# A change to a kernel

A Trainium2 kernel in raw Bass. Each change is traced through the code before it is run; then its result is given, and at the end why.

## The inputs

From the reference program:

~~~python
kernel_name = 'mk_macaron_d2_jaxref_r8_8c9dd1'
~~~

The reference program's inputs, by name, type and shape:

~~~text
L0_attn_x: float32 [4, 512, 128]
L0_attn_W_qkv: float32 [128, 3072]
L0_attn_RF: float32 [16, 64, 64]
L0_attn_W_out: float32 [1024, 128]
L0_attn_b_out: float32 [128]
L0_ffn_w_gate: float32 [16, 128]
L0_ffn_w1_e: float32 [16, 64, 128]
L0_ffn_w3_e: float32 [16, 64, 128]
L0_ffn_w2_e: float32 [16, 128, 64]
L0_ffn_w1_s: float32 [128, 128]
L0_ffn_w3_s: float32 [128, 128]
L0_ffn_w2_s: float32 [128, 128]
L1_attn_w_qkv: float32 [128, 3072]
L1_attn_w_o: float32 [1024, 128]
L1_attn_log_p: float32 [16, 1, 1]
L1_attn_log_a: float32 [16, 1, 1]
L1_attn_w1: float32 [32, 32]
L1_attn_b1: float32 [32]
L1_attn_w2: float32 [32, 16]
L1_attn_b2: float32 [16]
L1_ffn_Wg: float32 [128, 512]
L1_ffn_bg: float32 [512]
L1_ffn_Wu: float32 [128, 512]
L1_ffn_bu: float32 [512]
L1_ffn_Wd: float32 [512, 128]
L1_ffn_bd: float32 [128]
L1_ffn_Wq: float32 [128, 512]
L1_ffn_keys: float32 [4, 64, 2, 64]
L1_ffn_down_embed: float32 [512, 128]
L1_ffn_up_embed: float32 [512, 128]
~~~

## The kernel

This version passes the check below. Parts that the changes do not touch are left out, as marked.

~~~python
from contextlib import ExitStack
from concourse import bass, mybir
F32 = mybir.dt.float32
F16 = mybir.dt.float16
BF16 = mybir.dt.bfloat16
ALU = mybir.AluOpType
ACT = mybir.ActivationFunctionType
AX_X = mybir.AxisListType.X
class Lane:
    def __init__(self, sem):
        self.sem = sem
        self.items = []
        self.n = 0
    def add(self, fn, after=(), mark=True):
        self.items.append((fn, tuple(after), mark))
        if mark:
            self.n += 1
        return (self.sem, self.n)
    def issue(self, eng):
        seen = {}
        for fn, after, mark in self.items:
            for sem, value in after:
                if seen.get(sem.name, 0) < value:
                    eng.wait_ge(sem, value)
                    seen[sem.name] = value
            ins = fn(eng)
            if mark:
                ins.then_inc(self.sem, 1)
class Slot:
    def __init__(self, ap):
        self.ap = ap
        self.free = []
    def take(self):
        waits, self.free = self.free, []
        return waits
class Ring:
    def __init__(self, slots):
        self.slots = slots
        self.i = 0
    def next(self):
        s = self.slots[self.i % len(self.slots)]
        self.i += 1
        return s
def build(nc, t, out):
    with ExitStack() as ctx:
        def sb(name, shape, dt=F32):
            return ctx.enter_context(nc.sbuf_tensor(name, shape, dt))
        def sem(name):
            return ctx.enter_context(nc.semaphore(name))
        pe, act, dve, pool, sp = (Lane(sem(n)) for n in ("s_pe", "s_act", "s_dve", "s_pool", "s_sp"))
        PS = [Slot(ctx.enter_context(nc.psum_tensor(f"ps{i}", [128, 512], F32))) for i in range(8)]
# ... lines 52 to 54 left out
        idf = sb("idf", [128, 128])
# ... lines 56 to 60 left out
        def half(a, n):
            return park[:, a:a + n // 2].bitcast(F16)
# ... lines 63 to 66 left out
        parked = nc.dram_tensor("parked", (128, 3072), F32, kind="Internal").ap()
# ... lines 68 to 84 left out
        def r0(n, dt=F32):
            nonlocal o
            w = n if dt == F32 else n // 2
            v = reg0[:, o:o + w]
            o += w
            return v if dt == F32 else v.bitcast(dt)
# ... lines 91 to 100 left out
        NW = 24608
        work = sb("work", [128, NW])
        def wk(a, n, dt=F32):
            assert a + n <= NW
            v = work[:, a:a + n]
            return v if dt == F32 else v.bitcast(dt)
        ctb = wk(23000, 1024, BF16)[0:48, :]
        def mm(o_, l, r, start, stop, after=(), mark=False):
            return pe.add(lambda e: e.matmul(o_, l, r, start=start, stop=stop), after, mark)
        def tp(o_, i_, ident, after=(), mark=False):
            return pe.add(lambda e: e.transpose(o_, i_, ident), after, mark)
        def af(o_, i_, f, after=(), **kw):
            return act.add(lambda e: e.activation(o_, i_, f, **kw), after)
        def tt(lane, o_, a, b, op, after=()):
            return lane.add(lambda e: e.tensor_tensor(o_, a, b, op), after)
        def ts(lane, o_, a, s1, s2, op0, op1=None, after=()):
            if op1 is None:
                return lane.add(lambda e: e.tensor_scalar(o_, a, s1, None, op0), after)
            return lane.add(lambda e: e.tensor_scalar(o_, a, s1, s2, op0, op1), after)
        def stt(o_, a, s, b, op0, op1, after=(), **kw):
            return dve.add(lambda e: e.scalar_tensor_tensor(out=o_, in0=a, scalar=s, in1=b, op0=op0, op1=op1, **kw),
                           after)
        def cp(lane, o_, i_, after=()):
            return lane.add(lambda e: e.tensor_copy(o_, i_), after)
        def red(o_, i_, op, after=()):
            return dve.add(lambda e: e.tensor_reduce(o_, i_, AX_X, op), after)
        def ms(lane, o_, v, after=()):
            return lane.add(lambda e: e.memset(o_, v), after)
        loads = {}
        def load(key, dst, src, after=(), lane=sp):
            if key not in loads:
                loads[key] = [sem(f"l_{key}"), 0]
            s = loads[key]
            s[1] += 16
            sm = s[0]
            lane.add(lambda e: e.dma_start(dst, src).then_inc(sm, 16), after, False)
        def got(key):
            return (loads[key][0], loads[key][1])
# ... lines 139 to 183 left out
        k_idf = got("id")
        k_sel = cp(dve, sel.rearrange("p b n -> p (b n)"), wk(23000, 1024)[0:48, :], [got("cst")])
        def split(hi, lo, src, after, lane):
            a = af(hi, src, ACT.Copy, after)
            return tt(lane, lo, src, hi, ALU.subtract, [a, *after])
        k_gate = split(wg_h, wg_l, s_gate, [got("w13")], dve)
        k_w13 = split(w13_h, w13_l, s_w13, [got("w13")], dve)
        k_wv = split(wv_h, wv_l, s_wv, [got("a0")], pool)
        k_gu = split(wgu_h, wgu_l, s_gu, [got("f1")], pool)
        k_de = split(de_h, de_l, s_de, [got("f1")], pool)
        def fold(dst_h, dst_l, lefts, rights, n, after, ring):
            done = []
            for q in range(n):
# ... lines 197 to 201 left out
                h, l = dst_h[:, 512 * q:512 * q + 512], dst_l[:, 512 * q:512 * q + 512]
                a = af(h, bk.ap[:, :], ACT.Copy, [m])
                d = tt(dve, l, bk.ap[:, :], h, ALU.subtract, [a, m])
                bk.free = [d]
                done.append(d)
            return done[-1]
        mv = small[:, 0:32].rearrange("p (t s) -> p t s", s=2)
        rs = small[:, 32:96].rearrange("p (k t) -> p k t", t=16)
        bst = small[:, 96:192].rearrange("p (t s) -> p t s", s=6)
        XH = [Slot(park[:, 3072 + 512 * i:3584 + 512 * i]) for i in range(2)]
        xh_ring = Ring(XH)
        EPS = 1e-5
        behind = []
        def tick(n=1):
            for _ in range(n):
                if behind and next(behind[0], behind) is behind:
                    behind.pop(0)
        def layernorm(c, ready, xt_wait, xs, bk):
            r = slice(4 * c, 4 * c + 4)
# ... lines 221 to 243 left out
            for j in range(4):
                m = tp(bk.ap[:, 128 * j:128 * j + 128], xv[:, j, :], idf[:, :], [h, k_idf, *w], j == 3)
            xs.free = [m]
            s_ = slice(512 * c, 512 * c + 512)
            a = af(xth[:, s_], bk.ap[:, :], ACT.Copy, [m, *xt_wait])
            d = tt(dve, xtl[:, s_], bk.ap[:, :], xth[:, s_], ALU.subtract, [a, m, *xt_wait])
            bk.free = [d]
            yield
            return d
        def run(gen):
            while True:
                try:
                    next(gen)
                except StopIteration as end:
                    return end.value
        def norm_only(c, ready, xt_wait, xs, bk):
            d = yield from layernorm(c, ready, xt_wait, xs, bk)
            return (d,)
        def proj_t(o_, wh, wl, c, after, mark=True):
            s_ = slice(512 * c, 512 * c + 512)
            mm(o_, wh, xth[:, s_], True, False, after)
            mm(o_, wh, xtl[:, s_], False, False)
            return mm(o_, wl, xth[:, s_], False, True, mark=mark)
        def proj_n(o_, wh, wl, i, after, mark=True):
            s_ = slice(128 * i, 128 * i + 128)
            mm(o_, xth[:, s_], wh, True, False, after)
            mm(o_, xth[:, s_], wl, False, False)
            return mm(o_, xtl[:, s_], wh, False, True, mark=mark)
# ... lines 272 to 274 left out
        def spread(src, tiles, after, bk):
# ... lines 276 to 284 left out
            for q in range(len(tiles) // 4):
                w = bk.take()
                v = bk.ap[0:48, 0:256].bitcast(BF16)
                for j in range(4):
                    i = tiles[4 * q + j]
                    m = tp(v[:, 128 * j:128 * j + 128], spl[:, i, :, :].rearrange("p k e -> p (k e)"), idb[:, :],
                           [b, k_idb, *w], j == 3)
                s_ = slice(128 * tiles[4 * q], 128 * tiles[4 * q] + 512)
                d = cp(dve, ctb[:, s_], v, [m, *ct_free])
                bk.free = [d]
                done.append(d)
            ct_free = []
            return done
        G = wk(24024, 400)
        S = G[:, 0:64].rearrange("p (t e) -> p t e", t=4)
# ... lines 300 to 310 left out
        def norm_and_route(c, ready, xt_wait, xs, bk):
# ... lines 312 to 315 left out
            for i in range(4):
                m = proj_n(bk.ap[:, 16 * i:16 * i + 16], wg_h, wg_l, 4 * c + i, [xt, k_gate, *w], i == 3)
            z = af(G[:, 0:64], bk.ap[:, 0:64], ACT.Sigmoid, [m, *gate_free, *work_free])
            bk.free = [z]
            yield
# ... lines 321 to 327 left out
            f = tt(dve, g1, g1, g2, ALU.add, [c_, f])
            other = g1.unsqueeze(2).to_broadcast([128, 4, 4, 4])
            own = g1.unsqueeze(3).to_broadcast([128, 4, 4, 4])
            yield
            a = tt(dve, q1, other, own, ALU.is_gt, [f])
            b = tt(dve, q2, other, own, ALU.is_equal, [f])
            trb = tri[:, :, :].unsqueeze(1).to_broadcast([128, 4, 4, 4])
            b = tt(dve, q2, q2, trb, ALU.mult, [b, got("cst")])
            yield
            b = tt(dve, q1, q1, q2, ALU.add, [a, b])
            b = red(g2, q1, ALU.add, [b])
            b = ts(dve, g2, g2, 1.5, None, ALU.is_lt, after=[b])
            al = g2.unsqueeze(3).to_broadcast([128, 4, 4, 4])
            yield
            a = tt(dve, q1, S4, al, ALU.mult, [b])
            b = ts(dve, g3, g2, -1.0, None, ALU.add, after=[b])
            am = g3.unsqueeze(3).to_broadcast([128, 4, 4, 4])
            a = tt(dve, q1, q1, am, ALU.add, [a, b])
            yield
            for i in range(4):
                b = dve.add(lambda e, i=i: e.max(m8[:, i, :], q1f[:, i, :]), [a])
            yield
            thr = m8[:, :, 3:4].to_broadcast([128, 4, 16])
            b = tt(dve, q2f, q1f, thr, ALU.is_ge, [b])
            b = tt(dve, q2f, q2f, S, ALU.mult, [b])
# ... lines 353 to 355 left out
            a = dve.add(lambda e: e.reciprocal(w1_, w1_), [a])
            a = tt(dve, q2f, q2f, w1_.unsqueeze(2).to_broadcast([128, 4, 16]), ALU.mult, [a, b])
            yield
            ct = yield from spread(q2f, list(range(4 * c, 4 * c + 4)), [a], bk)
            gate_free = ct
            return xt, ct[0]
        def ffn0(prep, after):
            nonlocal ct_free
            H = [Slot(wk(4608 * i, 4608).rearrange("p (b n) -> p b n", b=9)) for i in range(2)]
            SG = Ring([Slot(wk(9216 + 512 * i, 512)) for i in range(3)])
            HU = Ring([Slot(wk(10752 + 512 * i, 512)) for i in range(3)])
            gr, ur, cr = Ring([PS[0], PS[1]]), Ring([PS[2], PS[3]]), Ring([PS[4], PS[5]])
            x_done = []
            def up(c):
                xt, ct = prep(c)
                hs = H[c % 2]
                hw = hs.take()
                done = []
                for b_ in range(9):
                    g_, u_ = gr.next(), ur.next()
                    mg = proj_t(g_.ap[:, :], w13_h[:, 128 * b_:128 * b_ + 128], w13_l[:, 128 * b_:128 * b_ + 128], c,
                                [xt, k_w13, *g_.take()])
                    n = 1152 + 128 * b_
                    mu = proj_t(u_.ap[:, :], w13_h[:, n:n + 128], w13_l[:, n:n + 128], c, u_.take())
                    sg = SG.next()
                    z = af(sg.ap, g_.ap[:, :], ACT.Silu, [mg, *sg.take(), *work_free])
                    g_.free = [z]
                    if b_ == 8:
                        f = tt(dve, hs.ap[:, b_, :], sg.ap, u_.ap[:, :], ALU.mult, [z, mu, *hw, *work_free])
                        sg.free = [f]
                        u_.free = [f]
                    else:
                        k_ = cr.next()
                        mc = mm(k_.ap[:, :], sel[:, b_, :], ctb[:, 512 * c:512 * c + 512], True, True,
                                [ct, k_sel, *k_.take()], True)
                        hu = HU.next()
                        y = tt(dve, hu.ap, sg.ap, u_.ap[:, :], ALU.mult, [z, mu, *hu.take(), *work_free])
                        sg.free = [y]
                        u_.free = [y]
                        f = tt(dve, hs.ap[:, b_, :], hu.ap, k_.ap[:, :], ALU.mult, [y, mc, *hw])
                        hu.free = [f]
                        k_.free = [f]
                    done.append(f)
                    tick(3)
                return done[-1]
            def down(c, h_done):
                bk = PS[6]
                w = bk.take()
                for j in range(4):
                    for b_ in range(9):
                        m = mm(bk.ap[:, 128 * j:128 * j + 128], H[c % 2].ap[:, b_, 128 * j:128 * j + 128], w2[:, b_, :],
                               b_ == 0, b_ == 8, [h_done, got("w2"), *w], j == 3 and b_ == 8)
                H[c % 2].free = [m]
                xv = x[:, 4 * c:4 * c + 4, :].rearrange("p t d -> p (t d)")
                f = stt(xv, bk.ap[:, :], 0.5, xv, ALU.mult, ALU.add, [m])
                bk.free = [f]
                x_done.append([f])
                after(c, [f], [m], xh_ring.next(), PS[7])
                return m
# ... lines 415 to 421 left out
        def attn0(prep, after):
            nonlocal ct_free
            PK = wk(0, 4096).rearrange("p (t n) -> p t n", t=4)
            VV = wk(4096, 4096).rearrange("p (t n) -> p t n", t=4)
            PQ = wk(8192, 4096).rearrange("p (b n) -> p b n", b=8)
            KVT = wk(12288, 1024).rearrange("p (b n) -> p b n", b=8)
            KW = wk(13312, 1024).rearrange("p (b n) -> p b n", b=8)
            KS = wk(14336, 16).rearrange("p (b n) -> p b n", b=8)
            NR = wk(14352, 64).rearrange("p (t e) -> p t e", t=4)
            z1 = ms(dve, KVT, 0.0, work_free)
            z1 = ms(dve, KS, 0.0, work_free)
            x_done = []
            ring = Ring([PS[0], PS[1], PS[2], PS[3]])
            kw_free, kv_free, pk_free, pq_free, nr_free, ks_free = [], [z1], [], [], [], [z1]
            for c in range(4):
                ev, evp = [], []
                xt = prep(c)[0]
                for j in range(4):
                    for n in range(2):
                        s_ = slice(512 * n, 512 * n + 512)
                        bk = ring.next()
                        m = proj_n(bk.ap[:, :], wkr_h[:, s_], wkr_l[:, s_], 4 * c + j, [xt, k_fold0, *bk.take()])
                        a = af(PK[:, j, s_], bk.ap[:, :], ACT.Relu, [m, *pk_free, *work_free])
                        bk.free = [a]
                        bk = ring.next()
                        m = proj_n(bk.ap[:, :], wv_h[:, s_], wv_l[:, s_], 4 * c + j, [k_wv, *bk.take()])
                        b = cp(dve, VV[:, j, s_], bk.ap[:, :], [m, *pk_free, *work_free])
                        bk.free = [b]
                        tick(2)
                        ev, evp = [a], [b]
                pq = []
                for p in range(8):
# ... lines 454 to 456 left out
                    if p % 2:
                        a = af(PQ[:, p, :], bk.ap[:, :], ACT.Relu, [m, *pq_free, *work_free])
                    else:
                        a = ts(dve, PQ[:, p, :], bk.ap[:, :], 0.0, None, ALU.max, after=[m, *pq_free, *work_free])
                    bk.free = [a]
                    pq.append(a)
                kb = PS[5]
                w = kb.take()
                for p in range(8):
                    for j in range(4):
                        m = mm(kb.ap[:, p:p + 1], PK[:, j, 128 * p:128 * p + 128], ones[:, 0:1], j == 0, j == 3,
                               [*ev, k_ones, *w], p == 7 and j == 3)
                a = cp(dve, KS[0:64, :, 0], kb.ap[0:64, 0:8], [m, *ks_free])
                ks = cp(dve, KS[64:128, :, 1], kb.ap[64:128, 0:8], [m, *ks_free])
                kb.free = [ks]
                kd = []
                for q in range(2):
                    bk = PS[6 + q]
                    w = bk.take()
                    for u in range(4):
                        p = 4 * q + u
                        for j in range(4):
                            m = mm(bk.ap[:, 128 * u:128 * u + 128], VV[:, j, 128 * p:128 * p + 128],
                                   PK[:, j, 128 * p:128 * p + 128], j == 0, j == 3, [*ev, *evp, *w], u == 3 and j == 3)
                    bv = bk.ap[:, :].rearrange("p (b n) -> p b n", b=4)
                    a = cp(dve, KVT[0:64, 4 * q:4 * q + 4, 0:64], bv[0:64, :, 0:64], [m, *kv_free])
                    b = cp(dve, KVT[64:128, 4 * q:4 * q + 4, 64:128], bv[64:128, :, 64:128], [m, *kv_free])
                    bk.free = [b]
                    kd.append(b)
                pk_free = [m]
                nb = PS[4]
                w = nb.take()
                for j in range(4):
                    for p in range(8):
                        m = mm(nb.ap[:, 16 * j + 2 * p:16 * j + 2 * p + 2], PQ[:, p, 128 * j:128 * j + 128], KS[:, p, :],
                               True, True, [pq[6], pq[7], ks, *w], j == 3 and p == 7)
                ks_free = [m]
                NRf = NR.rearrange("p t e -> p (t e)")
# ... lines 495 to 497 left out
                kw = []
                for q in range(2):
                    bk = PS[6 + q]
                    w = bk.take()
                    for u in range(4):
                        p = 4 * q + u
                        m = mm(bk.ap[:, 128 * u:128 * u + 128], KVT[:, p, :], wout[:, p, :], True, True,
                               [kd[q], got("a0"), *w], u == 3)
                    b = af(KW[:, 4 * q:4 * q + 4, :].rearrange("p b n -> p (b n)"), bk.ap[:, :], ACT.Copy,
                           [m, *kw_free])
                    bk.free = [b]
                    kw.append(b)
                kv_free = [m]
                ct = run(spread(NR, list(range(4 * c, 4 * c + 4)), [a], PS[5]))
                nr_free = [ct[0]]
                for p in range(8):
                    bk = ring.next()
                    m = mm(bk.ap[:, :], sel[:, p, :], ctb[:, 512 * c:512 * c + 512], True, True,
                           [ct[0], *bk.take()], True)
                    b = tt(dve, PQ[:, p, :], PQ[:, p, :], bk.ap[:, :], ALU.mult, [m, pq[p]])
                    bk.free = [b]
                ct_free = [m]
                bk = PS[4]
                w = bk.take()
                for j in range(4):
                    o_ = bk.ap[:, 128 * j:128 * j + 128]
                    mm(o_, ones[0:1, :], rows[0:1, 0:128], True, False, [got("f1"), *w])
                    for p in range(8):
                        m = mm(o_, PQ[:, p, 128 * j:128 * j + 128], KW[:, p, :], False, p == 7, [b, *kw],
                               j == 3 and p == 7)
                pq_free = [m]
                kw_free = [m]
                xv = x[:, 4 * c:4 * c + 4, :].rearrange("p t d -> p (t d)")
                f = tt(dve, xv, bk.ap[:, :], xv, ALU.add, [m])
                bk.free = [f]
                x_done.append([f])
                after(c, [f], [m], xh_ring.next(), PS[7])
            return x_done, [m, f]
        def ffn1(prep, after):
            PT = wk(0, 8192).rearrange("p (b n) -> p b n", b=4)
            HF = Slot(wk(8192, 4096).rearrange("p (b n) -> p b n", b=8))
            SG = Ring([Slot(wk(12288 + 512 * i, 512)) for i in range(2)])
            SM = Ring([Slot(wk(13312 + 512 * i, 512)) for i in range(2)])
            DD = Ring([Slot(wk(14336 + 2048 * i, 2048)) for i in range(2)])
            EE = Ring([Slot(wk(18432 + 512 * i, 512)) for i in range(8)])
            DG = Ring([Slot(wk(22528 + 512 * i, 512)) for i in range(2)])
            TK = Ring([Slot(wk(23552 + 416 * i, 416)) for i in range(2)])
            sr, tr = Ring([PS[4]]), Ring([PS[2], PS[3]])
            ptd = []
            pend = []
            def rank(i):
                xt = prep(i // 4)[0]
                bk = sr.next()
                m = proj_n(bk.ap[:, :], wk_h[:, :], wk_l[:, :], i, [xt, k_fold1, *bk.take()])
                sm = SM.next()
                a = af(sm.ap, bk.ap[:, :], ACT.Copy, [m, *sm.take(), *work_free])
                bk.free = [a]
                sv = sm.ap.rearrange("p (s h k) -> p s h k", s=2, h=4)
                tk = TK.next()
                w = [*tk.take(), *work_free]
                top = tk.ap[:, 0:64].rearrange("p (s h k) -> p s h k", s=2, h=4)
                cb = tk.ap[:, 64:320].rearrange("p (h a b) -> p h a b", h=4, a=8)
                cbf = tk.ap[:, 64:320].rearrange("p (h n) -> p h n", h=4)
                v8 = tk.ap[:, 320:352].rearrange("p (h k) -> p h k", h=4)
                e8 = tk.ap[:, 352:384].rearrange("p (h k) -> p h k", h=4)
                nm, zz, rz = (tk.ap[:, 384 + 4 * j:388 + 4 * j] for j in range(3))
                dd = DD.next()
                Dv = dd.ap.rearrange("p (h x y) -> p h x y", h=4, x=8)
                xb = sv[:, 0, :, 0:8].unsqueeze(3).to_broadcast([128, 4, 8, 64])
                yb = sv[:, 1, :, :].unsqueeze(2).to_broadcast([128, 4, 8, 64])
                dw = [a, *dd.take(), *work_free]
                dh = [tt(pool, Dv[:, h_], xb[:, h_], yb[:, h_], ALU.add, dw) for h_ in range(4)]
                for s_ in range(2):
                    for h_ in range(4):
                        b = dve.add(lambda e, s_=s_, h_=h_: e.max(top[:, s_, h_, :], sv[:, s_, h_, :]), [a, *w])
                sm.free = [b, dh[3]]
                b = tt(dve, cb, top[:, 0].unsqueeze(3).to_broadcast([128, 4, 8, 8]),
                       top[:, 1].unsqueeze(2).to_broadcast([128, 4, 8, 8]), ALU.add, [b])
                for h_ in range(4):
                    b = dve.add(lambda e, h_=h_: e.max(v8[:, h_, :], cbf[:, h_, :]), [b])
                n_ = ts(dve, nm, v8[:, :, 0], -1.0, None, ALU.mult, after=[b])
                b = tt(dve, e8, v8, nm.unsqueeze(2).to_broadcast([128, 4, 8]), ALU.add, [n_])
                z = af(tk.ap[:, 352:384], tk.ap[:, 352:384], ACT.Exp, [b])
                es = []
                for h_ in range(4):
                    ee = EE.next()
                    y = af(ee.ap, dd.ap[:, 512 * h_:512 * h_ + 512], ACT.Exp, [dh[h_], n_, *ee.take(), *work_free],
                           bias=nm[:, h_:h_ + 1])
                    es.append((ee, y))
                return i, tk, dd, es, z
            def weigh(i, tk, dd, es, z):
                v8 = tk.ap[:, 320:352].rearrange("p (h k) -> p h k", h=4)
                e8 = tk.ap[:, 352:384].rearrange("p (h k) -> p h k", h=4)
                zz, rz, sh = (tk.ap[:, 388 + 4 * j:392 + 4 * j] for j in range(3))
                acc = tk.ap[:, 400:401]
                b = red(zz, e8, ALU.add, [z])
                rz_ = dve.add(lambda e: e.reciprocal(rz, zz), [b])
                dg = DG.next()
                dgv = dg.ap.rearrange("p (h n) -> p h n", h=4)
                g_ = tt(pool, dgv, idf[:, :].unsqueeze(1).to_broadcast([128, 4, 128]),
                        rz.unsqueeze(2).to_broadcast([128, 4, 128]), ALU.mult, [rz_, k_idf, *dg.take(), *work_free])
                for h_ in range(4):
                    ee, y = es[h_]
                    f = stt(ee.ap, dd.ap[:, 512 * h_:512 * h_ + 512], v8[:, h_, 7:8], ee.ap, ALU.is_ge, ALU.mult,
                            [y], accum_out=sh[:, h_:h_ + 1])
                dd.free = [f]
                f = tt(dve, sh, sh, rz, ALU.mult, [f, rz_])
                f = red(acc, sh, ALU.add, [f])
                f = ts(dve, acc, acc, -1.0, 4.0, ALU.mult, ALU.add, after=[f])
                last = es[0][0].ap[:, 511:512]
                f = stt(last, acc, zz[:, 0:1], last, ALU.mult, ALU.add, [f])
                tk.free = [f, g_]
                bk = tr.next()
                w = bk.take()
                for q in range(4):
                    for h_ in range(4):
                        m = mm(bk.ap[:, 128 * q:128 * q + 128], es[h_][0].ap[:, 128 * q:128 * q + 128], dgv[:, h_, :],
                               h_ == 0, h_ == 3, [f, g_, *w], q == 3 and h_ == 3)
                for ee, y in es:
                    ee.free = [m]
                dg.free = [m]
                a = af(PT[:, :, 128 * i:128 * i + 128], bk.ap[:, :].rearrange("p (b n) -> p b n", b=4), ACT.Copy,
                       [m, *work_free])
                bk.free = [a]
                ptd.append(a)
                return g_
            gr, ur = Ring([PS[0], PS[1]]), Ring([PS[5]])
            x_done = []
            def up(c):
                xt = prep(c)[0]
                hs = HF
                hw = [*hs.take(), *work_free]
                for b_ in range(4):
                    g_, u_ = gr.next(), ur.next()
                    n = 128 * b_
                    mg = proj_t(g_.ap[:, :], wgu_h[:, n:n + 128], wgu_l[:, n:n + 128], c, [xt, k_gu, *g_.take()])
                    mu = proj_t(u_.ap[:, :], wgu_h[:, 512 + n:640 + n], wgu_l[:, 512 + n:640 + n], c, u_.take())
                    sg = SG.next()
                    z = af(sg.ap, g_.ap[:, :], ACT.Silu, [mg, got("f1"), *sg.take(), *work_free],
                           bias=bgu[:, b_:b_ + 1])
                    g_.free = [z]
                    f = stt(hs.ap[:, b_, :], u_.ap[:, :], bgu[:, 4 + b_:5 + b_], sg.ap, ALU.add, ALU.mult,
                            [z, mu, *hw])
                    sg.free = [f]
                    u_.free = [f]
                for b_ in range(4):
                    g_ = gr.next()
                    n = 128 * b_
                    mg = proj_t(g_.ap[:, :], de_h[:, n:n + 128], de_l[:, n:n + 128], c, [k_de, *g_.take()])
                    sg = SG.next()
                    z = af(sg.ap, g_.ap[:, :], ACT.Silu, [mg, *sg.take(), *work_free])
                    g_.free = [z]
                    f = tt(dve, hs.ap[:, 4 + b_, :], PT[:, b_, 512 * c:512 * c + 512], sg.ap, ALU.mult,
                           [z, ptd[4 * c + 3], *hw])
                    sg.free = [f]
                return f
            def down(c, h_done):
                bk = PS[6]
                w = bk.take()
                for j in range(4):
                    o_ = bk.ap[:, 128 * j:128 * j + 128]
                    mm(o_, ones[0:1, :], rows[0:1, 128:256], True, False, [got("f1"), k_ones, *w])
                    for b_ in range(8):
                        m = mm(o_, HF.ap[:, b_, 128 * j:128 * j + 128], wdue[:, b_, :], False, b_ == 7,
                               [h_done, k_fold1], j == 3 and b_ == 7)
                HF.free = [m]
                xv = x[:, 4 * c:4 * c + 4, :].rearrange("p t d -> p (t d)")
                f = stt(xv, bk.ap[:, :], 0.5, xv, ALU.mult, ALU.add, [m])
                bk.free = [f]
                x_done.append([f])
                after(c, [f], [m], xh_ring.next(), PS[7])
                return m
            for c in range(4):
                for j in range(4):
                    pend.append(rank(4 * c + j))
                    tick(2)
                    if len(pend) > 1:
                        g_ = weigh(*pend.pop(0))
                    tick(2)
                    if j == 1 and c:
                        m = down(c - 1, hd)
                g_ = weigh(*pend.pop(0))
                hd = up(c)
            m = down(3, hd)
            return x_done, [m, x_done[-1][0], g_]
        def tables1(w):
            w = [*w, got("a1"), got("dst")]
            kt, dn, w1d, w1k = (scr[:, a:b] for a, b in ((0, 640), (640, 1152), (1152, 1280), (1280, 1408)))
            z = af(pa[:, 0:2], pa[:, 0:2], ACT.Exp, w)
            z = af(pab[:, :, :], pab[:, :, :], ACT.Exp, w)
            z = af(pa[:, 0:2], pa[:, 0:2], ACT.Ln, [z], bias=1.0)
            z = af(pab[:, :, :], pab[:, :, :], ACT.Ln, [z], bias=1.0)
            a = af(kt, kt, ACT.Ln, [z, *w], scale=pa[:, 1:2], bias=1.0)
            n0 = ts(dve, pa[:, 2:3], pa[:, 0:1], -1.0, None, ALU.mult, after=[z])
            n1 = ts(dve, pab[:, 0, :], pab[:, 0, :], -1.0, None, ALU.mult, after=[z])
            k1 = ts(dve, kt, kt, pa[:, 2:3], None, ALU.mult, after=[a, n0])
            d = tt(dve, w1k[0:64, :], w1k[0:64, :], w1d[0:64, :], ALU.subtract, w)
            h = af(ws_h[:, :], w1d, ACT.Copy, w)
            e = tt(dve, ws_l[:, :], w1d, ws_h[:, :], ALU.subtract, [h])
            done = [e]
            for bk, r in ((PS[4], slice(0, 512)), (PS[6], slice(512, 640))):
                v = bk.ap[:, 0:r.stop - r.start]
                m = mm(v, w1k[0:64, :], kt[0:64, r], True, True, [d, k1, *bk.take()], True)
                h = af(ct_h[:, r], v, ACT.Copy, [m])
                e = tt(dve, ct_l[:, r], v, ct_h[:, r], ALU.subtract, [h, m])
                bk.free = [e]
                done.append(e)
            bk = PS[5]
            m = mm(bk.ap[:, 0:1], w1d[64:128, :], b2r[64:128, :], True, True, [*w, *bk.take()], True)
            e = tt(dve, b1c[:, :], b1c[:, :], bk.ap[:, 0:1], ALU.subtract, [m])
            bk.free = [e]
            done.append(e)
            for h in range(16):
                a = af(kn[:, h, :], dn, ACT.Ln, [z, *w, *reg0_free], scale=pab[:, 1, h:h + 1], bias=1.0)
                k2 = ts(pool, kn[:, h, :], kn[:, h, :], pab[:, 0, h:h + 1], b2b[:, h:h + 1], ALU.mult, ALU.add,
                        [a, n1])
            return [*done, k2]
        def attn1(xt, x_ready, after):
            xt = [xt(c)[0] for c in range(4)]
            FA = wk(0, 8192)
            QH, QL, KH, KL = (wk(8192 + 2048 * i, 2048, F16).rearrange("p (b n) -> p b n", b=8) for i in range(4))
            vx = scr[:, :].bitcast(F16).rearrange("p (i s h d) -> p i s h d", i=2, s=2, h=16)
            VX = [(vx[:, i, 0], vx[:, i, 1]) for i in range(2)]
            VX += [tuple(wk(16384 + 1040 * i + 520 * j, 520, F16).rearrange("p (h d) -> p h d", h=16)
                         for j in range(2)) for i in range(2)]
            TB = Ring([Slot(wk(18464 + 256 * i, 256, F16)) for i in range(4)])
            HL = Ring([Slot(v.rearrange("p (g s n) -> p g s n", g=8, s=2))
                       for v in (wk(19488, 512, F16), wk(20000, 512, F16), half(3072, 1024))])
            GB = Ring([Slot(wk(20512 + 512 * i, 512)) for i in range(4)])
            PB = Ring([Slot(park[:, 512 * i:512 * i + 512]) for i in range(4)])
            TP = Ring([Slot(v) for v in (wk(22560, 512, F16), half(2048, 1024), half(2560, 1024))])
            mxc = wk(23072, 256).rearrange("p (h q) -> p h q", h=16)
            OO = wk(23584, 1024)
# ... lines 731 to 734 left out
            for v in VX:
                ms(dve, v[0][:, :, 64:65], 1.0, work_free)
                v1 = ms(dve, v[1][:, :, 64:65], 0.0, work_free)
            qk_ring = Ring([PS[0], PS[1]])
            tr = Ring([PS[2], PS[3]])
            gr = Ring([PS[4], PS[5]])
            pv_ring = Ring([PS[6], PS[7], PS[5]])
            sc_ring = Ring([PS[4], PS[0], PS[1]])
            wf = [*work_free, *tabs]
            for b_ in PB.slots + HL.slots + TP.slots + GB.slots:
                b_.free = [*xt, *x_ready, *wf]
            ident = idf[:, :]
            st = {"qt": [], "vx": [], "oo": [], "mx": [], "mc": [], "v": None, "q": {}, "f": [[]] * 16}
            x_done = [[] for _ in range(4)]
            def project_qk(c, b0, b1, turning, on):
                def step(p, off, hi, lo, b0, b1, lane):
# ... lines 751 to 758 left out
                    b1.free = [b]
                    q_ = tt(pool, ra.ap, ra.ap, rb.ap, ALU.add, [a, b])
                    rb.free = [q_]
                    h = af(hi[:, p, :], ra.ap, ACT.Copy, [q_, *st["qt"], *wf])
                    l = tt(lane, lo[:, p, :], ra.ap, hi[:, p, :], ALU.subtract, [h, q_, *st["qt"], *wf])
                    ra.free = [l]
# ... lines 765 to 771 left out
            def project_v(c):
                pr = Ring([PS[0], PS[1]])
                for j in range(4):
                    for n in range(2):
# ... lines 776 to 779 left out
                        v = bk.ap[:, :].rearrange("p (h d) -> p h d", h=8)
                        h = af(hi, v, ACT.Copy, [m, *st["vx"], *wf])
                        v_ = tt(dve, lo, v, hi, ALU.subtract, [h, m, *st["vx"], *wf])
                        bk.free = [v_]
# ... lines 784 to 786 left out
            def score(u, h):
                J, i0 = u.J, u.i0
                bk = sc_ring.next()
                r = slice(64 * (h % 2), 64 * (h % 2) + 64)
                qh, ql, kh, kl = QH[r, h // 2, i0:i0 + 128], QL[r, h // 2, i0:i0 + 128], KH[r, h // 2, 0:J], \
                    KL[r, h // 2, 0:J]
                mm(bk.ap[:, 0:J], ql, kh, True, False, [*st["q"].values(), *bk.take()])
                mm(bk.ap[:, 0:J], qh, kh, False, False)
                m = mm(bk.ap[:, 0:J], qh, kl, False, True, mark=True)
                u.scores.append((h, bk, m))
                st["qt"] = [m]
            def add_bias(u):
                J = u.J
                h, bk, m = u.scores.pop(0)
                u.s0 = stt(u.F[:, 0:J // 4, h, :], bk.ap[:, 0:J].rearrange("p (a b) -> p a b", b=4), 0.125,
                           kn[:, h, 512 - J:512].rearrange("p (a b) -> p a b", b=4), ALU.mult, ALU.add,
                           [m, *st["f"][h], *wf])
                bk.free = [u.s0]
            def cut(u, q, lane=pool):
                hl = HL.next()
                w = hl.take()
                v = u.FL[:, 512 * q:512 * q + 512].rearrange("p (g n) -> p g n", g=8)
                a = af(hl.ap[:, :, 0, :], v, ACT.Copy, [u.s0, *w])
                b = tt(lane, hl.ap[:, :, 1, :], v, hl.ap[:, :, 0, :], ALU.subtract, [a, u.s0, *w])
                return hl, b
            def turn(hl, b, k):
# ... lines 813 to 815 left out
                for g in range(4):
                    n = 128 * (3 - g)
                    m_ = tp(v[:, n:n + 128], hl.ap[:, 4 * k + g].rearrange("p s n -> p (s n)"), idh[:, :],
                            [b, k_idh, *w], g == 3)
                if k == 1:
# ... lines 821 to 824 left out
            def sliding(tab, n):
                v = tab[:, n:n + 128]
                return bass.AP(v.tensor, v.offset, [[640, 128], [4, 4], [1, 128]])
            def hidden_mix(u, h, m):
                def out_(g):
                    bk, w, k, gb, z = m
                    n, f = 256 * k + 64 * g, 128 * (3 - g)
                    return mm(bk.ap[:, n:n + 64], gb.ap[:, f:f + 128], w2b[:, :], True, True, [z, *w], g == 3)
# ... lines 833 to 839 left out
                for g in range(4):
                    if h:
                        if g < 2:
                            mm(o4, idh[:, :], sliding((ct_h, ct_l)[g], n), g == 0, False, w)
                        else:
                            e = mm(bk.ap[:, :], (ws_h, ws_l)[g - 2][:, :], tb.ap, False, g == 3, [ready], g == 3)
                    if m:
# ... lines 847 to 856 left out
            def mlp(u, nxt, fill):
                nq = 4 * (u.it + 1)
                order = list(range(nq - 4, nq)) + list(range(nq - 4))
                steps = [(q, k) for q in order for k in range(2)]
                cuts = [cut(u, q, lane) for q, lane in zip(order[:2], (dve, pool))]
                af(small[:, 865:866], dummy, ACT.Gelu, z0)
                ta, hb, late, u.marks = [], [], [], []
                for n in range(len(steps) + 3):
                    if n < len(steps):
                        q, k = steps[n]
                        if k == 0 and n // 2 + 2 < len(order):
                            cuts.append(cut(u, order[n // 2 + 2]))
                        ta.append(turn(*cuts[n // 2], k))
                    h = m = None
                    if 1 <= n <= len(steps):
# ... lines 872 to 879 left out
                    tick(1)
                    if 1 <= n and len(fill) > 1:
                        fill.pop(0)()
                    if r:
                        hb.append(r)
                    if n >= 3 and k == 1:
                        fv = u.FL[:, 512 * q:512 * q + 512]
                        f_ = tt(dve, fv, fv, wb.ap[:, :], ALU.add, [m_, cuts[(n - 3) // 2][1]])
                        wb.free = [f_]
                        v = fv.rearrange("p (a h b) -> p a h b", h=16, b=4)
                        if q >= nq - 4:
                            d = 32 * q - u.i0
                            f_ = pool.add(lambda e, v=v, d=d: e.affine_select(
                                out=v, in_=v, compare_op=ALU.is_ge, fill=-3.0e38, base=-d,
                                pattern=[[-4, 8], [0, 16], [-1, 4]], channel_multiplier=1), [f_])
                            u.marks.append(f_)
                        late.append((q, v, f_))
                        while len(late) > (2 if q >= nq - 4 else 1):
                            peak(late.pop(0), u)
                af(small[:, 865:866], dummy, ACT.Exp, z0)
                for r in late:
                    peak(r, u)
                u.marks.append(f_)
            def peak(r, u):
                q, v, f = r
                u.mc = dve.add(lambda e: e.tensor_reduce(mxc[:, :, q], v.rearrange("p a h b -> p h a b"),
                                                         mybir.AxisListType.XY, ALU.max), [f, *st["mc"]])
            def window(u, nxt, fill):
# ... lines 908 to 912 left out
                if nxt:
                    score(nxt, 0)
                while fill:
                    fill.pop(0)()
                ex, tps = [], []
                for k_ in range(-1, 18):
                    k = k_ + 1
                    if k < 16:
                        pb = PB.next()
                        e_ = af(pb.ap[:, 0:J].rearrange("p (a b) -> p a b", b=4), u.F[:, 0:J // 4, k, :], ACT.Exp,
                                [b, *u.marks, *pb.take()], bias=mx[:, k:k + 1])
                        ex.append((pb, e_))
                        st["f"][k] = [e_]
                    k = k_
                    if 1 <= k <= 16:
# ... lines 928 to 930 left out
                        for jt in range(it + 1):
                            m = tp(bk.ap[:, 128 * jt:128 * jt + 128], pb.ap[:, 128 * jt:128 * jt + 128], ident,
                                   [e_, *w], jt == it)
                        pb.free = [m]
                        tps.append((tb, halves(bk, tb, J, m)))
                    if nxt and 1 <= k <= 16:
                        if k < 16:
                            score(nxt, k)
                        add_bias(nxt)
                    if k == 17:
                        out_steps = project_out(u)
                        out_steps.pop(0)()
                    if 2 <= k <= 17:
                        h = k - 2
# ... lines 945 to 956 left out
                        if h % 4 == 3:
# ... lines 958 to 960 left out
                            o2 = OO[:, 64 * (h - 3):64 * h + 64].rearrange("p (h d) -> p h d", h=4)
                            u.b = tt(dve, o2, v[:, :, 0:64], r_.unsqueeze(2).to_broadcast([128, 4, 64]),
                                     ALU.mult, [a, *st["oo"], *wf])
                            pvb.free = [u.b]
# ... lines 965 to 967 left out
            def halves(bk, tb, J, m):
                h = af(tb.ap[:, 0:J], bk.ap[:, 0:J], ACT.Copy, [m, *tb.take()])
                l = tt(dve, tb.ap[:, 512:512 + J], bk.ap[:, 0:J], tb.ap[:, 0:J], ALU.subtract, [h, m])
                bk.free = [l]
                return l
            def project_out(u):
                c, it = u.c, u.it
                tbs = []
                def turned(q):
                    b = u.b
                    bk, tb = tr.next(), TP.next()
                    w = bk.take()
                    for i in range(4):
                        n = 512 * q + 128 * i
                        m = tp(bk.ap[:, 128 * i:128 * i + 128], OO[:, n:n + 128], ident, [b, *w], i == 3)
                    tbs.append((tb, halves(bk, tb, 512, m)))
                    st["oo"] = [m]
                def product():
# ... lines 986 to 988 left out
                    for q in range(2):
                        tb, a = tbs[q]
                        for i in range(4):
                            n, r = 128 * i, slice(512 * q + 128 * i, 512 * q + 128 * i + 128)
                            mm(o_, tb.ap[:, 512 + n:640 + n], wo_h[:, r], q == 0 and i == 0, False, [a, *k_wa, *w])
                            mm(o_, tb.ap[:, n:n + 128], wo_h[:, r], False, False)
                            m = mm(o_, tb.ap[:, n:n + 128], wo_l[:, r], False, q == 1 and i == 3, mark=i == 3)
                        tb.free = [m]
                    xv = x[:, 4 * c + it, :]
                    f = tt(dve, xv, o_, xv, ALU.add, [m])
                    bk.free = [f]
                    x_done[c].append(f)
                    u.end = [m, f]
                    if it == 3:
                        after(c, [f], [m], XH[1], PS[6])
                return [lambda: turned(0), lambda: turned(1), product]
            def unit(c, it):
                u = Unit()
                u.c, u.it, u.i0, u.J = c, it, 128 * it, 128 * (it + 1)
                u.scores = []
                u.FL = FA[:, 0:16 * u.J]
                u.F = u.FL.rearrange("p (a h b) -> p a h b", h=16, b=4)
                return u
            units = [unit(c, it) for c in range(4) for it in range(4)]
            for f in project_qk(0, Ring([PS[0], PS[1]]), Ring([PS[4], PS[5]]), Ring(PB.slots + GB.slots), [dve, pool]):
                f()
            for h in range(16):
# ... lines 1016 to 1019 left out
            for u, nxt in zip(units, [*units[1:], None]):
                if u.it == 3 and u.c < 3:
                    for f in project_qk(u.c + 1, Ring([PS[6]]), Ring([PS[7]]), PB, [pool]):
                        fill[-1:-1] = [f, lambda: None]
                mlp(u, nxt, fill)
                fill = window(u, nxt, fill)
                if nxt and nxt.it == 0:
                    project_v(nxt.c)
            for f in fill:
                f()
            prev = u
            return u.end
        work_free, reg0_free = [], []
        k_rf = got("a0")
        fr = Ring([PS[1], PS[2]])
        fold(wq_h, wq_l, [s_qk[:, p, :] for p in range(8)], [s_rf[:, p, :] for p in range(8)], 2, [k_rf], fr)
        k_fold0 = fold(wkr_h, wkr_l, [s_qk[:, 8 + p, :] for p in range(8)], [s_rf[:, p, :] for p in range(8)], 2,
# ... lines 1037 to 1039 left out
        def following(kind):
            marks = []
            def put(*a):
                marks.append((yield from kind(*a)))
            def get(c):
                while len(marks) <= c:
                    tick()
                return marks[c]
            return get, lambda *a: behind.append(put(*a))
# ... lines 1049 to 1052 left out
        xr, free = ffn0(p0, hook)
# ... lines 1054 to 1063 left out
        work_free = free
        p2, hook = following(norm_and_route)
        xr, free = attn0(p1, hook)
        work_free = free
        p3, hook = following(norm_only)
        xr, free = ffn0(p2, hook)
        work_free = [*free, *k_wa]
# ... lines 1071 to 1073 left out
        xr, free = ffn1(p3, hook)
        work_free = free
# ... lines 1076 to 1079 left out
        free = attn1(p4, [(s_park, 16)], hook)
        work_free = free
        load("back", park[:, 0:3072], parked, [(s_park, 16), *free, p5(3)[0]])
        k_gu = k_de = k_fold1 = got("back")
        xr, free = ffn1(p5, lambda *a: None)
# ... lines 1085 to 1092 left out
        def _(e):
            sp.issue(e)
        @block.tensor
        def _(e):
            pe.issue(e)
        @block.scalar
        def _(e):
            act.issue(e)
        @block.vector
        def _(e):
            dve.issue(e)
        @block.gpsimd
        def _(e):
            pool.issue(e)
def _layout(i):
# ... lines 1108 to 1116 left out
    def pairs(a):
        b = np.zeros((a.shape[0] // 2, 128, 128), f4)
        b[:, :64, :64] = a[0::2]
        b[:, 64:, 64:] = a[1::2]
        return b.transpose(1, 0, 2)
# ... lines 1122 to 1134 left out
    def turned(a):
        return a.reshape(128, 16, 2, 32)[:, :, ::-1].reshape(128, 1024)
# ... lines 1137 to 1139 left out
    def spaced(a):
        b = np.zeros((a.shape[0], 4, a.shape[1], 4), f4)
        for j in range(4):
            b[:, j, :, j] = a
        return b.reshape(a.shape[0] * 4, a.shape[1] * 4)
# ... lines 1145 to 1150 left out
    t["b2b"] = np.tile(g["L1_attn_b2"][None], (128, 1))
    lp, la = g["L1_attn_log_p"].reshape(16), g["L1_attn_log_a"].reshape(16)
    t["lp_c"] = np.tile(np.repeat(lp, 4), 2)[:, None]
    t["la_c"] = np.tile(np.repeat(la, 4), 2)[:, None]
    t["pab"] = np.tile(np.stack([lp, la])[None], (128, 1, 1))
# ... lines 1156 to 1159 left out
    t["c_tri"] = np.tile((q[None, :] < q[:, None]).astype(f4)[None], (128, 1, 1))
# ... lines 1161 to 1164 left out
    t["c_rope"] = np.stack([np.tile(np.cos(emb).astype(f4).T, (2, 1)),
                            np.tile((np.sin(emb).astype(f4) * sign).T, (2, 1))], axis=1)
# ... lines 1167 to 1170 left out
def kernel(**inputs):
# ... lines 1172 to 1177 left out
    for name, a in _layout(inputs).items():
        arrays[f"in_{name}_dram"] = a
        t[name] = nc.dram_tensor(f"in_{name}_dram", a.shape, _mybir.dt.from_np(a.dtype), kind="ExternalInput").ap()
    o = nc.dram_tensor("out_0_dram", (4, 512, 128), _mybir.dt.float32, kind="ExternalOutput").ap()
# ... lines 1182 to 1185 left out
~~~

## The check

Each version is built for the chip and then run in the instruction-level simulator with its race detector on. The run must end, and the outputs must be finite and agree with the reference within bounds. A version can fail by a data race, a semaphore race, a deadlock, NaN or inf, wrong values, a read of memory that it has not written, or a refusal by the build. The simulator fills memory that was never written with NaN and refuses most reads of bytes that still belong to an earlier tile.

## Change 1, to the kernel above

~~~diff
--- before.py
+++ after.py
@@ -540,11 +540,10 @@
             SM = Ring([Slot(wk(13312 + 512 * i, 512)) for i in range(2)])
             DD = Ring([Slot(wk(14336 + 2048 * i, 2048)) for i in range(2)])
             EE = Ring([Slot(wk(18432 + 512 * i, 512)) for i in range(8)])
-            DG = Ring([Slot(wk(22528 + 512 * i, 512)) for i in range(2)])
-            TK = Ring([Slot(wk(23552 + 416 * i, 416)) for i in range(2)])
+            TK = Ring([Slot(wk(22528 + 416 * i, 416)) for i in range(3)])
             sr, tr = Ring([PS[4]]), Ring([PS[2], PS[3]])
             ptd = []
-            pend = []
+            pend, late = [], []
             def rank(i):
                 xt = prep(i // 4)[0]
                 bk = sr.next()
@@ -592,35 +591,37 @@
                 acc = tk.ap[:, 400:401]
                 b = red(zz, e8, ALU.add, [z])
                 rz_ = dve.add(lambda e: e.reciprocal(rz, zz), [b])
-                dg = DG.next()
-                dgv = dg.ap.rearrange("p (h n) -> p h n", h=4)
-                g_ = tt(pool, dgv, idf[:, :].unsqueeze(1).to_broadcast([128, 4, 128]),
-                        rz.unsqueeze(2).to_broadcast([128, 4, 128]), ALU.mult, [rz_, k_idf, *dg.take(), *work_free])
-                for h_ in range(4):
-                    ee, y = es[h_]
+                e = [ee.ap for ee, y in es]
+                for h_, (ee, y) in enumerate(es):
                     f = stt(ee.ap, dd.ap[:, 512 * h_:512 * h_ + 512], v8[:, h_, 7:8], ee.ap, ALU.is_ge, ALU.mult,
                             [y], accum_out=sh[:, h_:h_ + 1])
+                    if h_ % 2 == 0:
+                        g_ = af(ee.ap, ee.ap, ACT.Copy, [f, rz_], scale=rz[:, h_:h_ + 1])
+                    else:
+                        k = stt(e[h_ - 1], ee.ap, rz[:, h_:h_ + 1], e[h_ - 1], ALU.mult, ALU.add, [f, g_, rz_])
+                        ee.free = [k]
+                        if h_ == 1:
+                            k1 = k
                 dd.free = [f]
                 f = tt(dve, sh, sh, rz, ALU.mult, [f, rz_])
                 f = red(acc, sh, ALU.add, [f])
                 f = ts(dve, acc, acc, -1.0, 4.0, ALU.mult, ALU.add, after=[f])
-                last = es[0][0].ap[:, 511:512]
-                f = stt(last, acc, zz[:, 0:1], last, ALU.mult, ALU.add, [f])
-                tk.free = [f, g_]
+                f = tt(dve, e[2][:, 511:512], e[2][:, 511:512], acc, ALU.add, [f, k])
+                tk.free = [f]
+                g_ = tt(pool, e[0], e[0], e[2], ALU.add, [f, k, k1])
+                es[2][0].free = [g_]
+                late.append((i, es[0][0], g_))
+                return g_
+            def back(i, ee, g_):
                 bk = tr.next()
                 w = bk.take()
                 for q in range(4):
-                    for h_ in range(4):
-                        m = mm(bk.ap[:, 128 * q:128 * q + 128], es[h_][0].ap[:, 128 * q:128 * q + 128], dgv[:, h_, :],
-                               h_ == 0, h_ == 3, [f, g_, *w], q == 3 and h_ == 3)
-                for ee, y in es:
-                    ee.free = [m]
-                dg.free = [m]
+                    m = tp(bk.ap[:, 128 * q:128 * q + 128], ee.ap[:, 128 * q:128 * q + 128], idf[:, :], [g_, *w], q == 3)
+                ee.free = [m]
                 a = af(PT[:, :, 128 * i:128 * i + 128], bk.ap[:, :].rearrange("p (b n) -> p b n", b=4), ACT.Copy,
                        [m, *work_free])
                 bk.free = [a]
                 ptd.append(a)
-                return g_
             gr, ur = Ring([PS[0], PS[1]]), Ring([PS[5]])
             x_done = []
             def up(c):
@@ -640,6 +641,8 @@
                             [z, mu, *hw])
                     sg.free = [f]
                     u_.free = [f]
+                while late:
+                    back(*late.pop(0))
                 for b_ in range(4):
                     g_ = gr.next()
                     n = 128 * b_
@@ -671,11 +674,15 @@
                 for j in range(4):
                     pend.append(rank(4 * c + j))
                     tick(2)
+                    if late:
+                        back(*late.pop(0))
                     if len(pend) > 1:
                         g_ = weigh(*pend.pop(0))
                     tick(2)
                     if j == 1 and c:
                         m = down(c - 1, hd)
+                if late:
+                    back(*late.pop(0))
                 g_ = weigh(*pend.pop(0))
                 hd = up(c)
             m = down(3, hd)
~~~

### Trace

1. Hunks, in the diff's order.
 - Ring declarations: `DG` (two slots at 22528 in `work`) goes. `TK` moves to 22528 and has three slots of 416. `late = []` is new.
 - `weigh`: the diagonal multiply on Pool and its `k_idf` wait go. Per head the masking `stt` stays. Even heads are scaled on ScalarE by `rz`, and odd heads are folded into their even neighbour on VectorE. A Pool add then joins `e[0]` and `e[2]`. `tk.free` becomes `[f]`. The `free` lists of the `EE` slots are set at new places.
 - New `back`: four transposes of `es[0]` into a `tr` bank (PS[2] or PS[3]), then the copy to `PT`.
 - `up`: drains `late` before the second loop.
 - Main loop: `back` is called after `rank` and before `weigh`, and once more after the j loop.

2. `TK` space. Three slots span 22528, 22944 and 23360, ending at 23776, below NW = 24608. `EE` ends at 18432 + 4096 = 22528, so nothing overlaps it. The slots cross `ctb` (23000 to 24024), which the earlier stages use. The first writes to a slot, the `e.max(top...)` calls, wait on `w = [*tk.take(), *work_free]`, and later writes in the slot chain from them. Closed by that `w`.

3. Is `tk.free = [f]` enough, now that ScalarE reads `rz` from the slot? The reads are `g_ = af(ee.ap, ee.ap, ACT.Copy, [f, rz_], scale=rz[...])` for h = 0 and 2. The head 3 `k` waits on the head 2 `g_`; the head 0 `g_` is an earlier increment of the same ScalarE lane. The final `f` waits on `k`. The Exp reads of `nm` as bias precede `y`, on which the masks wait. Closed by `[f, k]`.

4. Arithmetic. Before, `acc * zz` was added to column 511 of unnormalised head 0, and `rz` scaled it back to `acc`. Now `acc` is added to `e[2][:, 511:512]`, already scaled by `rz`, after `k` has folded head 3 in. The sum over heads is the same. `acc` is a [128, 1] operand in a same-shape add. An activation takes a [128, 1] scale, and `tables1` already passes one. `k1` covers the e[0] fold for the Pool add. The formula holds.

5. Removed waits. `k_idf` is gone from `weigh`, and the transposes now read `idf`. `layernorm`'s transposes carry `[h, k_idf, *w]` on the same PE lane, and `xt` for these tiles needs them to have been issued earlier. In `issue`, a wait stops the queue for everything behind it, so `idf` is loaded by then. Nothing fails here.

6. `PT` order. `ptd.append(a)` now happens in `back`, in the order of `late`. For c = 0, `back(2)` runs after the j loop, `weigh(3)` appends, and `up(0)` drains `back(3)` before the loop that names `ptd[4 * c + 3]`. Index 3 exists at that point. Fine.

7. The `EE` slots need the whole loop run by hand. The ring has 8 slots and each `rank` takes 4: rank(0) takes slots 0 to 3, rank(1) 4 to 7, rank(2) 0 to 3, rank(3) 4 to 7. `take()` empties `free`.
 - j = 0: rank(0). `late` is empty and `pend` has one entry.
 - j = 1: rank(1). `late` is empty. weigh(0) sets `free` on slots 1 and 3 (`ee.free = [k]`) and slot 2 (`es[2][0].free = [g_]`). Slot 0 is not set; it only goes into `late`.
 - j = 2: rank(2) runs first. `EE.next()` gives slot 0, whose `free` is still `[]`. Only then comes `back(0)`, with its four transposes of slot 0 and `ee.free = [m]`, and then weigh(1).
 The list `[m]` is therefore set after the write that needed it has been recorded.

8. Does some other wait order rank(2)'s write of slot 0 behind `back(0)`'s reads? The write is `y = af(ee.ap, dd.ap[...], ACT.Exp, [dh[h_], n_, *ee.take(), *work_free], ...)` with h_ = 0.
 - `dh[0]` is a Pool add that waits on rank(2)'s `a` and on `dd.free` from weigh(0). It sits behind weigh(0)'s joining add `g_` in the Pool lane.
 - `n_` is VectorE work chained from rank(2)'s `a` and from `tk.take()`; slot 2 of `TK` is unused so far.
 - `a` waits on rank(2)'s projection and `sm.take()`. The projection is in the PE lane before `back(0)`.
 - `work_free` belongs to the stage before.
 None of these is a mark of `back(0)`'s transposes or of anything after them. The ScalarE copy that waits on them comes after the Exp in the ScalarE lane, so it orders nothing for it.

9. The other side: the transposes wait on `[g_, *w]`, where g_ is weigh(0)'s Pool add. Once that add has completed, PE may read slot 0 while ScalarE, as soon as rank(2)'s `dh[0]` and `n_` are in, may write it. The Trainium skill's architecture page says that the engines run in parallel and synchronise only through semaphores. A read on TensorE and a write on ScalarE of the same 512 columns have no path between them.

10. Could delays hide it? After `g_`, Pool still has `dh[0]` to run, so the transposes may well finish first and the values may be right. That is timing only, and a race detector asks for an ordering edge.

11. Other trips. At j = 3, rank(3) takes slot 4 before `back(1)`: the same gap. rank(4) takes slot 0 after `back(2)`, and rank(5) slot 4 after `back(3)`, both ordered because c = 0 was drained. rank(6) precedes `back(4)`, so the gap returns in every c. `back` sits one place too late for the two-tile ring.

12. Deadlock: each wait in `back` is on work recorded before it. No cycle appears.

13. Weighing. The layout and `layernorm` are partly left out, but the Exp's wait list is fully printed. The unordered pair in steps 7 to 9 exists on every schedule, while wrong values would need an unlucky one. The forecast is a data race on `EE` slot 0, between rank(2)'s Exp write and `back(0)`'s transpose reads, in the first `ffn1`.

Verdict before the run: it fails with a data race (chance of passing: 3 in 100).

### Result

The version failed with a data race.

~~~text
RaceCondition: Single-core race (core 0)
WRITE(work) without proper synchronization with prior op READ(work) which is PE instruction #1901, but this WRITE is only synchronized with PE instructions through #1900.
Prior Instruction I-2334 :  PE Matmult wait:S[s_pool]>=34 out=[dt.float32@ps2_set:[[512, 128], [1, 128]]] in=[dt.float32@idf_set:[[128, 128], [1, 128]], dt.float32@work_set+18432:[[24608, 128], [1, 128]]] start_tensor_calc=True stop_tensor_calc=True is_transpose=True tile_size=(128, 128) tile_position=(0, 0) 
Current Instruction I-13577 : ACT Activation wait:S[s_pool]>=35 out=[dt.float32@work_set+18432:[[24608, 128], [1, 512]]] in=[dt.float32@work_set+14336:[[24608, 128], [1, 512]], dt.float32@work_set+23744:[[24608, 128], [1, 1]], 1, 0] func=ActivationFunctionType.Exp  update:S[s_act]++1
~~~

## Trying a fix

Steps 7 to 9 found this. `work_set+18432` is `EE` slot 0; PE #1901, waiting for `s_pool` 34, is `back(0)`'s first transpose, and I-13577 is rank(2)'s head 0 Exp. `back` must set `ee.free` before `rank` takes the slot, at j = 3 too.

~~~diff
--- before.py
+++ after.py
@@ -673,8 +673,8 @@
             for c in range(4):
                 for j in range(4):
+                    if late:
+                        back(*late.pop(0))
                     pend.append(rank(4 * c + j))
                     tick(2)
-                    if late:
-                        back(*late.pop(0))
                     if len(pend) > 1:
                         g_ = weigh(*pend.pop(0))
~~~

At j = 2 and j = 3, `back` now records its transposes and `ee.free = [m]` before `rank` takes that slot, so the Exp waits on the last transpose. The next block's slots are freed by the calls after the loop and in `up`. `ptd` keeps its order. The transposes now precede the new projection in the PE lane, but wait only on work recorded earlier, so no cycle arises. A fault in the later stages, not reached by the failed run, remains the risk. Chance of passing: 91 in 100.

The patched version passed the check.

The pass confirms that the slot-0 Exp now waits for the last transpose and that the check finds no later fault behind it; the patched version was not run on a chip. It cures the fault with a semaphore wait. Given up is an overlap: at j = 2 and j = 3 the new projection stands in the PE lane behind transposes that wait on `weigh`'s Pool add. No other printed place needs mending.

## Why change 1 failed

A slot may be handed out again only after its last reader has put its mark into `free`, unless another wait already orders the new write after that reader; `take()` reads that list when the instruction is recorded, so a mark set later does not order that instruction. The rule comes from `Slot` and `Lane`.

A chip is exposed too: the Trainium skill's architecture page calls unsynchronised concurrent access to the same memory a real hazard. The passing kernel set `ee.free = [m]` for all four slots inside `weigh`, before the next `rank`.

The trace in hindsight. Steps 7 to 9 decided it, and they hold: the order rank(2), then `back(0)`, and the empty list that `ee.take()` returns. The failing run agrees with step 8 that no indirect path through Pool, VectorE or the projection orders the Exp behind the transposes. Step 10's guess on timing stays not run. Step 5 leans partly on `layernorm`, which is cut, though its transposes with `k_idf` are printed.

To carry over. When a change postpones a buffer's last reader, check by hand that its mark is in the slot's `free` list before the next `take()` of that same slot, counting ring slots against takes per trip, or that another wait orders the new write after that reader.
